# A change to a kernel

A Trainium2 kernel in raw Bass. Each change is traced through the code before it is run; then its result is given, and at the end why.

## The inputs

From the reference program:

~~~python
kernel_name = 'mk_conv_preact_d4_conv_nchw64_r2_4673d9'
~~~

The reference program's inputs, by name, type and shape:

~~~text
x: float32 [8, 32, 128, 128]
L0_conv_conv_w: float32 [32, 32, 3, 3]
L0_conv_conv_b: float32 [32]
L0_conv_bn_gamma: float32 [32]
L0_conv_bn_beta: float32 [32]
L0_conv_filt_x: float32 [1, 1, 3, 3]
L0_conv_filt_y: float32 [1, 1, 3, 3]
L1_conv_weight: float32 [32, 32, 3, 3]
L1_conv_bias: float32 [32]
L1_conv_op_w: float32 [81, 9]
L1_conv_op_b: float32 [81]
L2_conv_gate_w: float32 [1]
L2_conv_gate_b: float32 [1]
L3_conv_w1r: float32 [32, 32, 16, 16]
L3_conv_w1i: float32 [32, 32, 16, 16]
L3_conv_w2r: float32 [32, 32, 16, 16]
L3_conv_w2i: float32 [32, 32, 16, 16]
L3_conv_conv_w: float32 [32, 32, 3, 3]
L3_conv_conv_b: float32 [32]
~~~

## The kernel

This version passes the check below. Parts that the changes do not touch are left out, as marked.

~~~python
from contextlib import ExitStack
import concourse.bass as bass
from concourse import mybir
F32 = mybir.dt.float32
BF16 = mybir.dt.bfloat16
ALU = mybir.AluOpType
ACT = mybir.ActivationFunctionType
AX = mybir.AxisListType
B, C, H, W = 8, 32, 128, 128
P = 128
G = P // C
RB = H // G
PW = W + 2
PLANE = (H + 2) * PW
TAIL = 8
CR = 4
CHUNKS = RB // CR
SPAN = CR * PW
NPX = CR * W
TAPS = 9
STACKS = 3
COMBOS = 21
ITEMS = 2 * COMBOS
MODES = 16
KX = 2 * MODES
BIAS_ROWS = 3
PAIRS = [(0, 0), (1, 0), (2, 0), (0, 1), (1, 1), (0, 2)]
KROWS = BIAS_ROWS + TAPS * len(PAIRS)
GN_EPS = BN_EPS = 1e-5
MAG_EPS = 1e-6
TRING = 6
START = 1
NORM_SLOTS = ((14, 70), (143, 157))
EVAC_CREDIT = 1
TANH_CREDIT = 1
MIX_CREDIT = 2
SLOTS = CHUNKS * COMBOS
BATCH_ITEMS = 2 * SLOTS
LEAD = 2
QC = C // 4
CSPAN = (CR + 2) * PW
YPW = W + 4
CONST = {}
# ... lines 44 to 48 left out
NCONST = _at
def pool_item(i):
    if any(first <= i // 2 < last for first, last in NORM_SLOTS):
        return i % 2 == 1
    return i % 10 in (1, 4, 7)
# ... lines 54 to 58 left out
def stack_of(s):
    return s // 9 if s < 18 else 2
class Ticks:
    def __init__(self, eng, sem, base=0):
        self.eng, self.sem, self.base, self.n = eng, sem, base, 0
    def inc(self, ins):
        ins.then_inc(self.sem, 1)
        self.n += 1
        return ins
    def wait(self):
        self.eng.wait_ge(self.sem, START + self.base + self.n)
def four_layers(nc, x, conv0_w, conv0_b, bn_gamma, bn_beta, filt_x, filt_y, conv1_w, mix1_w, conv1_b, op_rows,
                gate_w, gate_b, w1r, w1i, w2r, w2i, conv3_w, conv3_b, consts, out):
    def dram(name, shape, dt=F32):
        return nc.dram_tensor(name, shape, dt, kind="Internal")
    PADDED = C * PLANE + TAIL
# ... lines 75 to 78 left out
    rows_dram = dram("rows_dram", (B, KROWS - BIAS_ROWS, H * PW), BF16)
# ... lines 80 to 85 left out
    def image_rows(t, b):
        flat = t.ap()[bass.ds(b, 1), 0:C * PLANE].rearrange("a (c h w) -> (a h) c w", c=C, w=PW)
        return flat
    def window(t, b, channels, first, n):
        planes = bass.AP(tensor=t, offset=0, ap=[[PADDED, B], [PLANE, channels], [RB * PW, G], [1, (RB - CR + 2) * PW + 2 + SPAN]])
        return planes[bass.ds(b, 1), :, :, bass.ds(first, n)].rearrange("a c g n -> (a c) g n")
    with ExitStack() as ctx:
        def sb(name, shape, dt=F32):
            return ctx.enter_context(nc.sbuf_tensor(name, shape, dt))
        def once(name):
            return ctx.enter_context(nc.semaphore(name))
        counted = []
        def sem(name):
            counted.append(once(name))
            return counted[-1]
        xh = sb("xh", [P, C, W])
        xn = sb("xn", [P, C, PW])
        tmp = sb("tmp", [P, C, W])
        ypb = sb("ypb", [P, C * YPW])
        stack = sb("stack", [P, 2, STACKS, G, SPAN])
        cstack = sb("cstack", [3 * C, G, CSPAN])
        norms = sb("norms", [P, 2, G, SPAN], BF16)
        ring = sb("ring", [P, TRING, 2 * NPX])
        lo = sb("lo", [P, 2, NPX])
        lo3 = sb("lo3", [P, NPX])
        sq = sb("sq", [P, NPX])
        k = sb("k", [P, NCONST])
        circ = sb("circ", [P, 8, P])
        opw = sb("opw", [P, COMBOS, P], BF16)
# ... lines 115 to 144 left out
        ps = ctx.enter_context(nc.psum_tensor("ps", [P, 8, NPX], F32))
        SUM, SIDE = 4, 6
        yp = ypb[:, :].rearrange("p (c w) -> p c w", c=C)
        z = ypb[:, 0:C * 2 * KX].rearrange("p (c r x) -> p c r x", c=C, r=2)
        stackf = stack[:, :, :, :, :].rearrange("p a s g n -> p (a s g n)")
        ringf = ring[:, :, :].rearrange("p a n -> p (a n)")
        stack0 = [stackf[0:3 * C, G * CSPAN * n:G * CSPAN * (n + 1)].rearrange("p (g n) -> p g n", g=G) for n in range(4)]
        op_in = stackf[0:KROWS, 0:COMBOS * P]
        shift = ringf[:, 4096:4096 + 5 * P].rearrange("p (a n) -> p a n", a=5)
        bst = ringf[:, 5120:5120 + B * CHUNKS * 6].rearrange("p (n s) -> p n s", s=6)
        op_rest = ringf[0:KROWS, 0:COMBOS * P]
        wm = stackf[:, 0:4 * C * 64].rearrange("p (r t o m) -> p r t o m", r=2, t=2, o=C)
        ys = ringf[:, 0:2048].rearrange("p (a b m) -> p a b m", a=8, b=B)
        v2 = stackf[0:KX, 0:C * B * 2 * MODES].rearrange("p (o b m) -> p o b m", o=C, b=B)
        v2b = xn[0:KX, :, :].rearrange("p c w -> p (c w)")[:, 0:C * 2 * MODES].rearrange("p (o m) -> p o m", o=C)
        u = ringf[:, 2048:4096].rearrange("p (m n) -> p m n", m=C // 2)
        xh2 = ypb[:, 0:C * W].rearrange("p (c w) -> p c w", c=C)
        tmp2 = stackf[:, C * B * 2 * MODES:C * B * 2 * MODES + C * W].rearrange("p (c w) -> p c w", c=C)
        def const(name, rows=P):
            a, b = CONST[name]
            return k[0:rows, a:b]
# ... lines 166 to 170 left out
            def __init__(self, name):
                self.stats, self.mean, self.dev, self.var, self.shifted, self.root, self.out = (
                    sem(f"{name}_{s}") for s in ("stats", "mean", "dev", "var", "shifted", "root", "out"))
        gn0, gn1, gn2, gn3 = Norm("gn0"), Norm("gn1"), Norm("gn2"), Norm("gn3")
        const_loaded, par_loaded, zero_ready, init_done, op_ready, filt_ready = (once(n) for n in (
            "const_loaded", "par_loaded", "zero_ready", "init_done", "op_ready", "filt_ready"))
        border_done = sem("border_done")
        step0, head_step, tail_step = sem("step0"), sem("head_step"), sem("tail_step")
        x_loaded, xn0_stored, conv0_mm, conv0_evac, conv0_stat = (sem(n) for n in ("x_loaded", "xn0_stored", "conv0_mm", "conv0_evac", "conv0_stat"))
        stack0_loaded = [sem(f"stack0_loaded{n}") for n in range(4)]
        y_stored = [sem("y_stored0"), sem("y_stored1")]
        bn_dev, bn_mat, bn_var, bn_sd, bn_ready = (once(n) for n in ("bn_dev", "bn_mat", "bn_var", "bn_sd", "bn_ready"))
        xh_loaded, y_loaded, bn_applied, relu_done, c5_mm, c3_mm, c3_sq, c5_used, c3_used = (sem(n) for n in (
# ... lines 184 to 187 left out
        stack_loaded, norms_loaded = [sem("stack_loaded0"), sem("stack_loaded1")], [sem("norms_loaded0"), sem("norms_loaded1")]
        spread_mm, tanh_done, prod_dve, prod_pool, mix_mm, sum_evac = (sem(n) for n in (
            "spread_mm", "tanh_done", "prod_dve", "prod_pool", "mix_mm", "sum_evac"))
# ... lines 191 to 200 left out
        out_stored = [sem("out_stored0"), sem("out_stored1")]
        def settle(eng):
            eng.nop(nofuse=True)
        block = ctx.enter_context(nc.Block())
        PARS = 14
        BORDERS = (2 * (2 * 2 + 1) + 4) * B
        HALF = CHUNKS // 2
        pool_items = sum(pool_item(n) for n in range(BATCH_ITEMS))
        dve_items = BATCH_ITEMS - pool_items
        LOAD_STACK = 16 * 4 * STACKS
        LOAD_CONV = 16 * 3
        X2_SLOT, NORM2_SLOT, GRAY_SLOT, ATT_SLOT = 14, 18, 31, 42
        NORM3_SLOT, DFT_SLOT = 50, 62
        BN_SLOT, RELU_SLOT, FILT_SLOT, FILT_STEP = 64, 71, 75, 8
        NORM1_SLOT, CHAN_SLOT = 141, 151
        NEXT_SLOT = 158
        @block.sync
        def _(sp):
            def rows_in(tile, image, loaded):
                rows = image.rearrange("a c h w -> (a h) c w")
                for h0 in (0, H // 2):
                    sp.dma_start(tile[h0:h0 + H // 2, :, :], rows[h0:h0 + H // 2]).then_inc(loaded, 16)
            def at(t, b):
                return t[bass.ds(b, 1)]
            def conv_window(dst, src, b, chunk, loaded):
                for dx in range(3):
                    sp.dma_start(dst[C * dx:C * dx + C, :, :], window(src, b, C, chunk * CR * PW + dx, CSPAN)).then_inc(loaded, 16)
            def layer1_chunk(b, chunk):
                par = chunk % 2
                for j in range(4 * STACKS):
                    s, q = divmod(j, 4)
                    dy, dx = divmod(min(j, 8), 3)
                    sp.dma_start(stack[C * q:C * q + C, par, s, :, :],
                                 window(pad1, b, C, (chunk * CR + dy) * PW + dx, SPAN)).then_inc(stack_loaded[par], 16)
                rows = rows_dram.ap()[bass.ds(b, 1)].rearrange("a k (g n) -> (a k) g n", g=G)
                sp.dma_start(norms[BIAS_ROWS:KROWS, par, :, :], rows[:, :, chunk * SPAN:chunk * SPAN + SPAN]).then_inc(norms_loaded[par], 16)
            sp.dma_start(k[:, :], consts[:, 0:NCONST]).then_inc(const_loaded, 16)
            sp.dma_start(ringf[:, 4096:4096 + 5 * P], consts[:, NCONST:NCONST + 5 * P]).then_inc(const_loaded, 16)
            for dst, src in ((op_in, op_rows), (w_mix[:, :, :], mix1_w), (w_conv[:, 0, :, :], conv0_w), (w_conv1[:, :, :], conv1_w),
                             (w_conv[:, 1, :, :], conv3_w), (bias[:, 0:1], conv0_b), (bias[:, 1:2], conv1_b), (bias[:, 2:3], conv3_b),
                             (gam[:, 0:C], bn_gamma.partition_broadcast(P)), (gam[:, C:2 * C], bn_beta.partition_broadcast(P)),
                             (fil[:, 0:TAPS], filt_x.partition_broadcast(P)), (fil[:, TAPS:], filt_y.partition_broadcast(P)),
# ... lines 243 to 246 left out
            for b in range(B):
# ... lines 248 to 252 left out
                                 rp[0:3, 0, :]).then_inc(border_done, 16)
                for pad in (pad0, pad1, pad3):
                    sp.dma_start(pad.ap()[b:b + 1, C * PLANE:PADDED], tmp[0:1, 0, 0:TAIL]).then_inc(border_done, 16)
                sp.dma_start(parts_dram.ap()[b:b + 1, 3 * PLANE:], rp[0:1, 0, 0:TAIL]).then_inc(border_done, 16)
            sp.wait_ge(border_done, START + 16 * BORDERS)
            sp.wait_ge(op_ready, 1)
            def store_padded0(b):
                sp.wait_ge(gn0.out, START + b + 1)
                sp.dma_start(image_rows(pad0, b)[1:H + 1], xn[:, :, :]).then_inc(xn0_stored, 16)
            def pass1(b, last):
                sp.wait_ge(xn0_stored, START + 16 * (b + 1))
                settle(sp)
                for chunk in range(CHUNKS):
# ... lines 266 to 278 left out
            for par in range(2):
                sp.wait_ge(y_stored[par], START + 16 * B * HALF)
            def load_y(h):
                rows_in(tmp, at(y_dram, h), y_loaded)
            def load_x(h):
                rows_in(xh, at(x, h), xh_loaded)
            def store_x1(h):
                sp.wait_ge(gn1.stats, START + h + 1)
                sp.dma_start(x1_dram[bass.ds(h, 1)].rearrange("a c h w -> (a h) c w"), xh[:, :, :]).then_inc(x1_stored, 16)
            def store_xn1(h):
                sp.wait_ge(gn1.out, START + h + 1)
                sp.dma_start(image_rows(pad1, h)[1:H + 1], xn[:, :, :]).then_inc(xn1_stored, 16)
            def store_norms(h):
                sp.wait_ge(norm_split, START + h + 1)
                own = parts_dram.ap()[bass.ds(h, 1), 0:3 * PLANE].rearrange("a (c h w) -> (a h) c w", c=3, w=PW)
                sp.dma_start(own[1:H + 1], rp[:, :, :]).then_inc(parts_stored, 16)
            def spread_norms(h):
# ... lines 296 to 298 left out
                for n, (_, part) in enumerate(PAIRS):
                    for dy in range(3):
                        r0 = TAPS * n + 3 * dy
                        first = part * PLANE + dy * PW
                        sp.dma_start(rows_dram.ap()[bass.ds(h, 1), r0:r0 + 3].rearrange("a k n -> (a k) n"),
                                     shifted[bass.ds(h, 1), :, first:first + H * PW].rearrange("a k n -> (a k) n")).then_inc(rows_stored, 16)
            def first_chunk(h):
                sp.wait_ge(xn1_stored, START + 16 * (h + 1))
# ... lines 307 to 317 left out
            def store_x3(t):
                sp.wait_ge(x3_done, START + 4 * (t + 1))
                sp.dma_start(x3_dram[bass.ds(t, 1)].rearrange("a c h w -> (a h) c w"), xh[:, :, :]).then_inc(x3_stored, 16)
# ... lines 321 to 339 left out
            def tail_steps(t, c, heads):
                if c == 5:
                    tail_loads(t, heads)
                if c == NORM3_SLOT:
                    store_x3(t)
                if c == DFT_SLOT:
                    store_xn3(t)
                if c >= FILT_SLOT - 5 and (c - FILT_SLOT + 5) % FILT_STEP == 0 and (c - FILT_SLOT + 5) // FILT_STEP < CHUNKS:
                    conv3_chunk(t, (c - FILT_SLOT + 5) // FILT_STEP)
            def head_steps(h, c):
                if c == NORM3_SLOT + 1:
                    sp.wait_ge(x3_done, START + 4 * (h - 1))
                    sp.wait_ge(x1_stored, START + 16 * h)
                    settle(sp)
                    load_y(h)
                if c == DFT_SLOT + 1:
                    sp.wait_ge(x3_stored, START + 16 * (h - 1))
                    sp.wait_ge(gn3.out, START + h - 1)
                    settle(sp)
                    load_x(h)
                if c == NORM1_SLOT + 1:
                    store_x1(h)
                if c == CHAN_SLOT - 1:
                    store_xn1(h)
                if c == CHAN_SLOT + 4:
                    store_norms(h)
                    spread_norms(h)
                if c == NEXT_SLOT:
                    sp.wait_ge(mix_mm, START + MIX_CREDIT + h * SLOTS - COMBOS)
                    first_chunk(h)
# ... lines 370 to 403 left out
            with sp.Fori(0, B // 2) as i:
# ... lines 405 to 409 left out
                for par, (xt, lt) in enumerate(((xh, tmp), (xh2, tmp2))):
                    sp.wait_ge(out_done, START + 8 * (2 * i + par + 1))
                    settle(sp)
                    sp.dma_start(out[bass.ds(2 * i + par, 1)].rearrange("a c h w -> (a h) c w"), xt[:, :, :]).then_inc(out_stored[par], 16)
            for par in range(2):
                sp.wait_ge(out_stored[par], START + 16 * B // 2)
        @block.tensor
        def _(pe):
# ... lines 418 to 422 left out
            def group_vars(gn, n):
# ... lines 424 to 426 left out
                m.then_inc(gn.var, 1)
            def conv(layer, tile, bank, done, rows=(0, 1, 2)):
                for dy in rows:
                    for g in range(G):
# ... lines 431 to 450 left out
            pass1(B - 1, True)
            pe.wait_ge(bn_dev, 1)
            pe.matmul(ps[:, 0, 0:1], const("same_o"), bagg[:, 0:1], start=True, stop=True).then_inc(bn_mat, 1)
            pe.wait_ge(bn_dev, 2)
            pe.matmul(ps[:, 1, 0:2 * C], const("quarter"), bexp[:, :], start=True, stop=True).then_inc(bn_mat, 1)
            pe.wait_ge(filt_ready, 1)
            pe.wait_ge(op_ready, 1)
            pe.wait_ge(bn_ready, 1)
            def filter5(h, n, d0, d1):
                if d0 == 0:
                    pe.wait_ge(relu_done, START + 4 * h + n // 2 + 1)
                    pe.wait_ge(c5_used, START + 8 * h + n)
                for d in range(d0, d1):
                    m = pe.matmul(ps[:, SIDE, :], circ[:, d, :], yp[:, 4 * n:4 * n + 4, 4 - d:4 - d + W], start=d == 0, stop=d == 4)
                if d1 == 5:
                    m.then_inc(c5_mm, 1)
            def filter3(h, n, d0, d1, after):
# ... lines 468 to 473 left out
                if d1 == 3:
                    m.then_inc(c3_mm, 1)
            def conv3_chunk(t, chunk, dy, head):
                if dy == 0:
                    pe.wait_ge(cstack_loaded, START + LOAD_CONV * (t * CHUNKS + chunk + 1))
                    if head is not None:
                        pe.wait_ge(c3_sq, START + 8 * head + chunk)
                    pe.wait_ge(conv3_evac, START + t * CHUNKS + chunk)
                conv(1, cstack, SIDE + 1, conv3_mm, (dy,))
# ... lines 483 to 502 left out
            def dft_columns(t):
# ... lines 504 to 511 left out
                m.then_inc(dftw_mm, 1)
            def head_steps(h, c, conv0):
                n, part = divmod(c - FILT_SLOT, FILT_STEP)
                if 0 <= n < 8 and part < 5:
                    if c == FILT_SLOT and conv0 is not None:
                        pe.wait_ge(dftw_copy, START + 3 * (h - 1))
                    filter5(h, n, part, part + 1)
                if 0 <= n < 8 and part >= 5:
                    filter3(h, n, part - 5, part - 4, None if conv0 is None else conv0 + n + 1)
                if c == NORM1_SLOT + 2:
                    pe.wait_ge(c5_used, START + 8 * (h + 1))
                    group_means(gn1, h)
                if c == NORM1_SLOT + 3:
                    group_vars(gn1, h)
            def tail_steps(t, c, head):
                if c == NORM2_SLOT + 5:
                    group_means(gn2, t)
                if c == NORM2_SLOT + 6:
                    group_vars(gn2, t)
                if c == GRAY_SLOT + 5:
                    blur(t)
                if c == GRAY_SLOT + 7:
                    sobel(t)
                if c == NORM3_SLOT + 5:
                    group_means(gn3, t)
                if c == NORM3_SLOT + 6:
                    group_vars(gn3, t)
                if c >= DFT_SLOT and (c - DFT_SLOT) % 2 == 0 and (c - DFT_SLOT) // 2 < 4:
                    dft_rows(t, (c - DFT_SLOT) // 2)
                if c == DFT_SLOT + 8:
                    dft_columns(t)
                n, part = divmod(c - FILT_SLOT, FILT_STEP)
                if 0 <= n < CHUNKS and part in (1, 2, 3):
                    conv3_chunk(t, n, part - 1, head)
            def layer1(b, tail, head):
                def spread(b, c, halves=(0, 1)):
                    chunk, s = divmod(c, COMBOS)
                    par = chunk % 2
                    if s == 0 and 0 in halves:
                        pe.wait_ge(norms_loaded[par], START + 16 * (b * HALF + chunk // 2 + 1))
                    for half in halves:
                        n = 2 * c + half
                        pe.wait_ge(tanh_done, START + b * BATCH_ITEMS + n)
                        settle(pe)
                        for e in range(2):
                            m = pe.matmul(ps[:, 2 * half + e, :], opw[:, s, :],
                                          norms[:, par, 2 * half + e, :].rearrange("p (r w) -> p r w", w=PW)[:, :, 0:W], start=True, stop=True)
                        m.then_inc(spread_mm, 1)
                def mix(c):
                    chunk, s = divmod(c, COMBOS)
                    par = chunk % 2
                    if s == 0:
                        pe.wait_ge(stack_loaded[par], START + LOAD_STACK * (b * HALF + chunk // 2 + 1))
                        pe.wait_ge(sum_evac, START + b * CHUNKS + chunk)
                        for n in range(STACKS):
                            for g in range(G):
                                pe.matmul(ps[C * g:C * g + C, SUM + par, :], w_conv1[:, n, :],
                                          stack[:, par, n, g, :].rearrange("p (r w) -> p r w", w=PW)[:, :, 0:W], start=n == 0, stop=False)
                    pool = sum(pool_item(n) for n in range(2 * c + 2))
                    pe.wait_ge(prod_dve, START + b * dve_items + 2 * c + 2 - pool)
                    pe.wait_ge(prod_pool, START + b * pool_items + pool)
                    for g in range(G):
                        m = pe.matmul(ps[C * g:C * g + C, SUM + par, :], w_mix[:, s, :],
                                      ring[:, (2 * c + g // 2) % TRING, NPX * (g % 2):NPX * (g % 2) + NPX], start=False, stop=s == COMBOS - 1)
                    m.then_inc(mix_mm, 1)
                if not tail:
                    for c in range(LEAD):
                        spread(b, c)
                for c in range(SLOTS):
                    for half in range(2):
                        if c + LEAD < SLOTS:
                            spread(b, c + LEAD, (half,))
                        elif head:
                            spread(b + 1, c + LEAD - SLOTS, (half,))
                        if head and half == 0:
                            head_steps(b + 1, c, (b - 1) * CHUNKS if tail else None)
                    if tail:
                        tail_steps(b - 1, c, b + 1 if head else None)
                    mix(c)
            for c in range(SLOTS):
                head_steps(0, c, None)
            layer1(0, False, True)
            with pe.Fori(1, B - 1) as b:
                layer1(b, True, True)
            layer1(B - 1, True, False)
# ... lines 597 to 639 left out
        def _(act):
            def rows_of(image, b, chunk):
                return image[bass.ds(b, 1)].rearrange("a c (g r) w -> g (a c) (r w)", g=G)[:, :, chunk * NPX:chunk * NPX + NPX]
# ... lines 643 to 653 left out
            def group_root(gn, n):
                act.wait_ge(gn.shifted, START + n + 1)
                nc.scalar.activation(rstd[:, :], sd[:, :], ACT.Sqrt).then_inc(gn.root, 1)
# ... lines 657 to 661 left out
            def gradient(h, n):
                act.wait_ge(c3_mm, START + 8 * h + n + 1)
                act.wait_ge(c3_used, START + 8 * h + n)
                nc.scalar.activation(sq[:, :], ps[:, SIDE + 1, :], ACT.Square).then_inc(c3_sq, 1)
            def squares(h, q):
                act.wait_ge(gn1.out, START + h + 1)
                nc.scalar.activation(tmp[:, QC * q:QC * q + QC, :], xn[:, QC * q:QC * q + QC, 1:W + 1], ACT.Square).then_inc(norm_sq, 1)
            def head_steps(h, c):
                if 0 <= c - RELU_SLOT < 4:
                    relu(h, c - RELU_SLOT)
                n, part = divmod(c - FILT_SLOT - FILT_STEP, FILT_STEP)
                if 0 <= n < 8 and part == 0:
                    gradient(h, n)
                if c == NORM1_SLOT + 4:
                    group_root(gn1, h)
                if 0 <= c - NORM1_SLOT - 9 < 4:
                    squares(h, c - NORM1_SLOT - 9)
                if c == CHAN_SLOT + 3:
                    act.wait_ge(norm_sum, START + 4 * (h + 1))
                    nc.scalar.activation(rn[:, :], r2[:, :], ACT.Sqrt).then_inc(norm_root, 1)
# ... lines 682 to 687 left out
            def tail_steps(t, c):
                if c == NORM2_SLOT + 7:
                    group_root(gn2, t)
                if c == NORM3_SLOT + 7:
                    group_root(gn3, t)
                if c == GRAY_SLOT + 6:
                    act.wait_ge(dog_mm, START + t + 1)
                    nc.scalar.copy(dog[:, 1:W + 1], ps[:, SIDE + 1, 0:W]).then_inc(dog_copy, 1)
                if c == GRAY_SLOT + 8:
                    act.wait_ge(sob_mm, START + t + 1)
                    nc.scalar.activation(r2[:, :], ps[:, SIDE, 0:W], ACT.Square)
                    nc.scalar.activation(rn[:, :], ps[:, SIDE + 1, 0:W], ACT.Square).then_inc(sob_sq, 1)
                if c == GRAY_SLOT + 9:
                    act.wait_ge(mag_sum, START + t + 1)
                    nc.scalar.activation(rn[:, :], ra[:, :], ACT.Sqrt).then_inc(mag_root, 1)
                    act.wait_ge(mag_root, START + t + 1)
                    nc.scalar.activation(r2[:, :], rn[:, :], ACT.Tanh, scale=gate_h[:, 0:1], bias=gate_h[:, 1:2]).then_inc(att_tanh, 1)
                if c > DFT_SLOT and (c - DFT_SLOT) % 2 == 1 and (c - DFT_SLOT) // 2 < 4:
                    n = (c - DFT_SLOT) // 2
                    act.wait_ge(dfth_mm, START + 4 * t + n + 1)
                    nc.scalar.copy(z[:, QC * n:QC * n + QC, :, :].rearrange("p c r x -> p (c r x)"), ps[:, SIDE, :]).then_inc(dfth_copy, 1)
                if c == RELU_SLOT:
                    act.wait_ge(dftw_mm, START + t + 1)
                    spectrum = ps[:, SIDE, 0:8 * 2 * MODES].rearrange("p (x r y) -> p r x y", x=8, r=2)
                    for n, (r, sign) in enumerate(((1, -1.0), (0, 1.0), (1, 1.0))):
                        nc.scalar.activation(cs[:, n, :, :, :, bass.ds(t, 1)].rearrange("p t x y b -> p (t x) (y b)"),
                                             spectrum[:, r, :, :], ACT.Copy, scale=sign).then_inc(dftw_copy, 1)
                n, part = divmod(c - FILT_SLOT, FILT_STEP)
                if 0 <= n < CHUNKS and part == 4:
                    conv3_out(t, n)
            def layer1(b, tail, head):
                def sum_out(b, chunk):
                    par = chunk % 2
                    act.wait_ge(mix_mm, START + MIX_CREDIT + b * SLOTS + (chunk + 1) * COMBOS)
                    act.wait_ge(l1_stored[par], START + 16 * (b * HALF + chunk // 2))
                    nc.scalar.activation(lo[:, par, :], ps[:, SUM + par, :], ACT.Identity, bias=bias[:, 1:2]).then_inc(sum_evac, 1)
                    act.wait_ge(sum_evac, START + EVAC_CREDIT + b * CHUNKS + chunk + 1)
                    act.dma_start(rows_of(l1_dram, b, chunk), lo[:, par, :]).then_inc(l1_stored[par], 16)
                for c in range(SLOTS):
                    for half in range(2):
                        n = 2 * c + half
                        act.wait_ge(spread_mm, START + b * BATCH_ITEMS + n + 1)
                        act.wait_ge(mix_mm, START + b * SLOTS + c)
                        nc.scalar.activation(ring[:, n % TRING, :], ps[:, 2 * half:2 * half + 2, :].rearrange("p a n -> p (a n)"),
                                             ACT.Tanh).then_inc(tanh_done, 1)
                    chunk, s = divmod(c, COMBOS)
                    if s == 3 and chunk:
                        sum_out(b, chunk - 1)
                    elif s == 3 and tail:
                        sum_out(b - 1, CHUNKS - 1)
                    if tail:
# ... lines 739 to 757 left out
            with act.Fori(0, B) as b:
                act.wait_ge(idfth_mm, START + 2 * b)
                nc.scalar.copy(v2b, v2[:, :, bass.ds(b, 1), :].rearrange("p o b m -> p (o b) m")).then_inc(slice_done, 1)
                for half in range(2):
                    act.wait_ge(idfth_mm, START + 2 * b + half + 1)
# ... lines 763 to 766 left out
        def product(eng, b, n):
            chunk, s, half = n // ITEMS, n % ITEMS // 2, n % 2
            par = chunk % 2
            eng.wait_ge(tanh_done, START + TANH_CREDIT + b * BATCH_ITEMS + n + 1)
            eng.wait_ge(stack_loaded[par], START + LOAD_STACK * (b * HALF + chunk // 2 + 1))
            pixels = stack[:, par, stack_of(s), 2 * half:2 * half + 2, :].rearrange("p g (r w) -> p (g r) w", w=PW)[:, :, 0:W]
            slot = ring[:, n % TRING, :].rearrange("p (r w) -> p r w", w=W)
            return eng.tensor_tensor(slot, slot, pixels, ALU.mult)
        @block.gpsimd
        def _(pool):
            for s in counted:
                pool.sem_inc(s, START)
            for s, credit in ((conv0_evac, EVAC_CREDIT), (conv0_stat, EVAC_CREDIT), (sum_evac, EVAC_CREDIT),
                              (tanh_done, TANH_CREDIT), (mix_mm, MIX_CREDIT)):
                pool.sem_inc(s, credit)
            nc.gpsimd.memset(powers[:, :], -0.5)
            nc.gpsimd.memset(bsm[:, 6:7], 0.0).then_inc(init_done, 1)
            pool.wait_ge(init_done, 1)
            def group_root(gn, n):
                pool.wait_ge(gn.shifted, START + n + 1)
                nc.gpsimd.tensor_tensor(rstd[:, :], sd[:, :], powers[:, :], ALU.pow).then_inc(gn.root, 1)
            def pass1(b, last):
                if not last:
                    group_root(gn0, b + 1)
            group_root(gn0, 0)
            with pool.Fori(0, B - 1) as b:
                pass1(b, False)
            pool.wait_ge(bn_var, 1)
            nc.gpsimd.tensor_tensor(rstd[:, :], sd[:, :], powers[:, :], ALU.pow).then_inc(bn_sd, 1)
            with pool.Fori(0, B) as b:
                for n in range(BATCH_ITEMS):
                    if pool_item(n):
                        product(nc.gpsimd, b, n).then_inc(prod_pool, 1)
        @block.vector
        def _(dve):
            def quarter(tile, q):
                return tile[:, QC * q:QC * q + QC, :]
# ... lines 804 to 821 left out
            GN_TICKS = 4
            def group_shift(gn, n):
                dve.wait_ge(gn.var, START + n + 1)
                nc.vector.tensor_scalar(sd[:, :], ps[:, SIDE, 0:C], GN_EPS, None, ALU.add).then_inc(gn.shifted, 1)
            def normalise(gn, n, q, t=None):
                if q == 0:
                    dve.wait_ge(gn.root, START + n + 1)
# ... lines 829 to 840 left out
            t = Ticks(dve, step0)
            t.inc(nc.vector.memset(opw[:, :, :], 0.0))
            t.wait()
            dve.wait_ge(const_loaded, 32)
            dve.wait_ge(par_loaded, 16 * PARS)
            nc.vector.tensor_scalar(gate_h[:, :], gate[:, :], 0.5, None, ALU.mult)
            parts = const("parts", KROWS)
            opf = opw[0:KROWS, :, :].rearrange("p s n -> p (s n)")
            t.inc(nc.vector.tensor_copy(opf, op_in))
            t.wait()
            t.inc(nc.vector.tensor_tensor(op_in, op_in, opf, ALU.subtract))
            t.wait()
            t.inc(nc.vector.tensor_scalar(op_rest, opf, parts[:, 0:1], None, ALU.mult))
            t.wait()
# ... lines 855 to 860 left out
            t.wait()
            nc.vector.memset(bsm[:, 1:2], 0.0).then_inc(op_ready, 1)
            t.inc(nc.vector.tensor_tensor(f3[:, :], fil[:, 0:TAPS], fil[:, TAPS:], ALU.subtract))
            t.inc(nc.vector.memset(f5[:, :, :], 0.0))
# ... lines 865 to 941 left out
            HEAD_TICKS, TAIL_TICKS = GN_TICKS + 5, 2 * GN_TICKS + 3
            def head_steps(h, c, t, first=False):
                if 0 <= c - BN_SLOT < 4:
                    q = c - BN_SLOT
                    if q == 0:
                        dve.wait_ge(y_loaded, START + 32 * (h + 1))
                    for ch in range(QC * q, QC * q + QC):
                        m = nc.vector.tensor_scalar(tmp[:, ch, :], tmp[:, ch, :], bn_a[:, ch:ch + 1], bn_b[:, ch:ch + 1], ALU.mult, ALU.add)
                    m.then_inc(bn_applied, 1)
                n, part = divmod(c - FILT_SLOT, FILT_STEP)
                if 0 <= n < 8 and part == 5:
                    if n == 0:
                        dve.wait_ge(xh_loaded, START + 32 * (h + 1))
                    dve.wait_ge(c5_mm, START + 8 * h + n + 1)
                    xs = xh[:, 4 * n:4 * n + 4, :].rearrange("p c w -> p (c w)")
                    nc.vector.tensor_tensor(xs, xs, ps[:, SIDE, :], ALU.add).then_inc(c5_used, 1)
                n, part = divmod(c - FILT_SLOT - FILT_STEP, FILT_STEP)
                if 0 <= n < 8 and part == 0:
                    dve.wait_ge(c3_sq, START + 8 * h + n + 1)
                    dve.wait_ge(c5_used, START + 8 * h + n + 1)
                    xs = xh[:, 4 * n:4 * n + 4, :].rearrange("p c w -> p (c w)")
                    nc.vector.tensor_tensor(xs, xs, sq[:, :], ALU.add).then_inc(c3_used, 1)
                if 0 <= n < 8 and n % 2 == 1 and part == 1:
                    dve.wait_ge(c3_used, START + 8 * h + n + 1)
                    group_stats(gn1, n // 2)
                if c == NORM1_SLOT + 2:
                    group_deviations(gn1, h, t)
                if c == NORM1_SLOT + 3:
                    group_shift(gn1, h)
                if 0 <= c - NORM1_SLOT - 4 < 4:
                    q = c - NORM1_SLOT - 4
                    if q == 0 and not first:
                        dve.wait_ge(xn3_stored, START + 48 * (h - 1))
                        dve.wait_ge(dfth_mm, START + 4 * (h - 1))
                    m = normalise(gn1, h, q, t)
                    if q == 3:
                        t.inc(m)
                        t.wait()
                        for col in (0, PW - 1):
                            m = nc.vector.memset(xn[:, :, col:col + 1], 0.0)
                        m.then_inc(gn1.out, 1)
                if c == CHAN_SLOT + 2:
                    dve.wait_ge(norm_sq, START + 4 * (h + 1))
                    for q in range(4):
                        nc.vector.tensor_reduce(r2[:, 32 * q:32 * q + 32], tmp[:, :, 32 * q:32 * q + 32].rearrange("p c w -> p w c"),
                                                AX.X, ALU.add).then_inc(norm_sum, 1)
                if c == CHAN_SLOT + 3:
                    dve.wait_ge(norm_root, START + h + 1)
                    dve.wait_ge(parts_stored, START + 16 * h)
                    nc.vector.tensor_copy(rp[:, 0, 1:W + 1], rn[:, :]).then_inc(head_step, 1)
                    t.n += 1
                    t.wait()
                    t.inc(nc.vector.tensor_tensor(ra[:, :], rn[:, :], rp[:, 0, 1:W + 1], ALU.subtract))
                    t.wait()
                    t.inc(nc.vector.tensor_copy(rp[:, 1, 1:W + 1], ra[:, :]))
                    t.wait()
                    nc.vector.tensor_tensor(r2[:, :], ra[:, :], rp[:, 1, 1:W + 1], ALU.subtract).then_inc(norm_split_in, 1)
                    dve.wait_ge(norm_split_in, START + h + 1)
                    nc.vector.tensor_copy(rp[:, 2, 1:W + 1], r2[:, :]).then_inc(norm_split, 1)
            def tail_steps(t_, c, t, heads):
                if 0 <= c - X2_SLOT < 4:
                    q = c - X2_SLOT
                    if q == 0:
                        dve.wait_ge(x1_loaded, START + 32 * (t_ + 1))
                        dve.wait_ge(l1_loaded, START + 32 * (t_ + 1))
                    nc.vector.tensor_tensor(quarter(xh, q), quarter(xh, q), quarter(tmp, q), ALU.add).then_inc(x2_done, 1)
                if 0 <= c - NORM2_SLOT - 1 < 4:
                    q = c - NORM2_SLOT - 1
                    dve.wait_ge(x2_done, START + 4 * t_ + q + 1)
                    group_stats(gn2, q)
                if c == NORM2_SLOT + 5:
                    group_deviations(gn2, t_, t)
                if c == NORM2_SLOT + 6:
                    group_shift(gn2, t_)
                if 0 <= c - NORM2_SLOT - 8 < 4:
                    q = c - NORM2_SLOT - 8
                    if q == 0:
                        dve.wait_ge(xn1_stored, START + 16 * heads)
                        dve.wait_ge(norm_sq, START + 4 * heads)
                    m = normalise(gn2, t_, q, t)
                    if q == 3:
                        m.then_inc(gn2.out, 1)
                if 0 <= c - GRAY_SLOT < 4:
                    q = c - GRAY_SLOT
                    dve.wait_ge(gn2.out, START + t_ + 1)
                    nc.vector.tensor_reduce(gray[:, 2 + 32 * q:34 + 32 * q], xn[:, :, 1 + 32 * q:33 + 32 * q].rearrange("p c w -> p w c"),
                                            AX.X, ALU.add).then_inc(gray_done, 1)
                if c == GRAY_SLOT + 8:
                    dve.wait_ge(sob_sq, START + t_ + 1)
                    nc.vector.scalar_tensor_tensor(out=ra[:, :], in0=r2[:, :], scalar=MAG_EPS, in1=rn[:, :], op0=ALU.add, op1=ALU.add).then_inc(mag_sum, 1)
                if c == GRAY_SLOT + 10:
                    dve.wait_ge(att_tanh, START + t_ + 1)
                    nc.vector.tensor_scalar(ra[:, :], r2[:, :], 0.5, 1.5, ALU.mult, ALU.add).then_inc(gain_done, 1)
                if 0 <= c - ATT_SLOT < 4:
                    q = c - ATT_SLOT
                    dve.wait_ge(gain_done, START + t_ + 1)
                    gain = ra[:, :].rearrange("p (a w) -> p a w", a=1).to_broadcast([P, QC, W])
                    nc.vector.tensor_tensor(quarter(tmp, q), xn[:, QC * q:QC * q + QC, 1:W + 1], gain, ALU.mult).then_inc(att_mul, 1)
                if 0 <= c - ATT_SLOT - 4 < 4:
                    q = c - ATT_SLOT - 4
                    dve.wait_ge(att_mul, START + 4 * t_ + q + 1)
                    nc.vector.tensor_tensor(quarter(xh, q), quarter(xh, q), quarter(tmp, q), ALU.add).then_inc(x3_done, 1)
                if 0 <= c - NORM3_SLOT - 1 < 4:
                    q = c - NORM3_SLOT - 1
                    dve.wait_ge(x3_done, START + 4 * t_ + q + 1)
                    group_stats(gn3, q)
                if c == NORM3_SLOT + 5:
                    group_deviations(gn3, t_, t)
                if c == NORM3_SLOT + 6:
                    group_shift(gn3, t_)
                if 0 <= c - NORM3_SLOT - 8 < 4:
                    q = c - NORM3_SLOT - 8
                    m = normalise(gn3, t_, q, t)
                    if q == 3:
                        t.inc(m)
                        t.wait()
                        nc.vector.tensor_copy(xn[:, :, 0:1], xn[:, :, W:W + 1])
                        nc.vector.tensor_copy(xn[:, :, PW - 1:PW], xn[:, :, 1:2]).then_inc(gn3.out, 1)
# ... lines 1060 to 1082 left out
            with dve.Fori(0, B // 2) as i:
                for par, (xt, lt) in enumerate(((xh, tmp), (xh2, tmp2))):
# ... lines 1085 to 1087 left out
                    for half in range(2):
                        dve.wait_ge(idftw_mm, START + 2 * b + half + 1)
                        for q in range(4):
                            def pick(tile):
                                return tile[:, 16 * half:16 * half + 16, :].rearrange("p (n q) w -> p n q w", q=4)[:, :, q, :]
                            g = ps[:, 4 + q, :].rearrange("p (n w) -> p n w", n=4)
                            nc.vector.tensor_tensor(pick(lt), pick(lt), g, ALU.mult).then_inc(out_mul, 1)
                            dve.wait_ge(out_mul, START + 8 * b + 4 * half + q + 1)
                            nc.vector.tensor_tensor(pick(xt), pick(xt), pick(lt), ALU.add).then_inc(out_done, 1)
def _by_column(w_oikk):
    import numpy as np
    return np.transpose(w_oikk, (3, 1, 2, 0)).reshape(3 * C, 3, C)
def _stacked(w_oikk):
    import numpy as np
    w = np.transpose(w_oikk.reshape(C, C, TAPS), (2, 1, 0))
    r = np.zeros((4, C, STACKS, C), w.dtype)
    for j in range(TAPS):
        r[j % 4, :, j // 4, :] = w[j]
    return r.reshape(P, STACKS, C)
def _constants():
    import numpy as np
    k = np.zeros((P, NCONST + 5 * P), np.float64)
    def put(name, a):
        lo, hi = CONST[name]
        k[:a.shape[0], lo:hi] = a
    h = np.arange(P)
    put("mean", np.full((P, P), 1.0 / (2 * H)))
    put("var", np.full((P, P), 1.0 / (H * W)))
    put("same_o", (h[:, None] % C == h[None, :] % C) / G)
    put("quarter", np.full((P, P), 1.0 / G))
    put("eye_o", (h[:, None] % C == np.arange(C)[None, :]) * 1.0)
    k[:, NCONST:] = np.concatenate([h[:, None] == (h[None, :] - a) % H for a in range(5)], 1) * 1.0
    ax = np.arange(5) - 2.0
    g = [np.exp(-(ax[:, None] ** 2 + ax[None, :] ** 2) / (2.0 * s * s)) for s in (1.0, 2.0)]
    k5 = (g[0] / g[0].sum() - g[1] / g[1].sum()) / C
    band = lambda col, r: sum(col[d] * (h[:, None] == h[None, :] + d - r) for d in range(len(col)))
    put("dog", np.concatenate([band(k5[:, d], 2) for d in range(5)], 1))
    sob = [(-1, -2, -1), (1, 2, 1), (-1, 0, 1), (-2, 0, 2), (-1, 0, 1)]
    put("sobel", np.concatenate([band(c, 1) for c in sob], 1))
    kx = np.concatenate([np.arange(MODES), np.arange(H - MODES, H)])
    th = 2 * np.pi * np.outer(h, kx) / H
    put("dft_h", np.concatenate([np.cos(th), -np.sin(th)], 1))
    ky = np.arange(MODES)
    tw = 2 * np.pi * np.outer(h, ky) / W
    put("dft_w", np.concatenate([np.cos(tw), -np.sin(tw), np.sin(tw), np.cos(tw)], 1))
    put("idft_h", np.concatenate([np.cos(th.T), np.sin(th.T)], 1))
    a = (np.where(ky == 0, 1.0, 2.0) / (H * W))[:, None]
    cw, sw = a * np.cos(tw.T), a * np.sin(tw.T)
    put("idft_w", np.tile(np.concatenate([cw, -sw, -sw, -cw], 0), (2, 1)))
    put("parts", np.array([[float(p == r) for p in range(3)] for r in range(BIAS_ROWS)]
                          + [[float(p == wp) for p in range(3)] for wp, _ in PAIRS for _ in range(TAPS)]))
    return k.astype(np.float32)
def kernel(**inputs):
    import numpy as np
    import concourse.bacc as _bacc
    from concourse.bass_utils import run_bass_kernel_spmd as _run
    v = {n: np.asarray(a) for n, a in inputs.items()}
    op_w, op_b = v["L1_conv_op_w"], v["L1_conv_op_b"]
    w1 = v["L1_conv_weight"].reshape(C, C, TAPS)
    op_rows = np.zeros((KROWS, COMBOS, 4, C), np.float32)
    mix = np.zeros((4, C, COMBOS, C), np.float32)
    for s in range(COMBOS):
        for q in range(4):
            if tap_pair(s, q) is None:
                continue
            j, kk = tap_pair(s, q)
            op_rows[:BIAS_ROWS, s, q, :] = op_b[TAPS * j + kk]
            for n in range(len(PAIRS)):
                op_rows[BIAS_ROWS + TAPS * n:BIAS_ROWS + TAPS * n + TAPS, s, q, :] = op_w[TAPS * j + kk][:, None]
            mix[q, :, s, :] = w1[:, :, kk]
    tile4 = lambda a: np.tile(a.reshape(C, 1), (G, 1))
    arrays = {
        "x": v["x"], "conv0_w": _by_column(v["L0_conv_conv_w"]), "conv0_b": tile4(v["L0_conv_conv_b"]),
        "bn_gamma": v["L0_conv_bn_gamma"], "bn_beta": v["L0_conv_bn_beta"],
        "filt_x": v["L0_conv_filt_x"].reshape(TAPS), "filt_y": v["L0_conv_filt_y"].reshape(TAPS),
        "conv1_w": _stacked(np.transpose(v["L1_conv_weight"], (1, 0, 2, 3))), "mix1_w": mix.reshape(P, COMBOS, C),
        "conv1_b": tile4(v["L1_conv_bias"]), "op_rows": op_rows.reshape(KROWS, COMBOS * P),
        "gate_w": v["L2_conv_gate_w"], "gate_b": v["L2_conv_gate_b"],
        "w1r": v["L3_conv_w1r"], "w1i": v["L3_conv_w1i"], "w2r": v["L3_conv_w2r"], "w2i": v["L3_conv_w2i"],
        "conv3_w": _by_column(v["L3_conv_conv_w"]), "conv3_b": tile4(v["L3_conv_conv_b"]), "consts": _constants(),
    }
    nc = _bacc.Bacc("TRN2", target_bir_lowering=False, num_devices=1)
    given, args = {}, []
    for name, a in arrays.items():
        a = np.ascontiguousarray(a)
        given["in_" + name] = a
        args.append(nc.dram_tensor("in_" + name, a.shape, mybir.dt.from_np(a.dtype), kind="ExternalInput").ap())
    args.append(nc.dram_tensor("out_0", (B, C, H, W), F32, kind="ExternalOutput").ap())
    four_layers(nc, *args)
    r = _run(nc, [given], core_ids=[0])
    return r.results[0]["out_0"]
~~~

## The check

Each version is built for the chip and then run in the instruction-level simulator with its race detector on. The run must end, and the outputs must be finite and agree with the reference within bounds. A version can fail by a data race, a semaphore race, a deadlock, NaN or inf, wrong values, a read of memory that it has not written, or a refusal by the build. The simulator fills memory that was never written with NaN and refuses most reads of bytes that still belong to an earlier tile.

## Change 1, to the kernel above

~~~diff
--- before.py
+++ after.py
@@ -33,6 +33,7 @@
 NORM_SLOTS = ((14, 70), (143, 157))
 EVAC_CREDIT = 1
 TANH_CREDIT = 1
+PROD_CREDIT = 2
 MIX_CREDIT = 2
 SLOTS = CHUNKS * COMBOS
 BATCH_ITEMS = 2 * SLOTS
@@ -104,7 +105,7 @@
         ypb = sb("ypb", [P, C * YPW])
         stack = sb("stack", [P, 2, STACKS, G, SPAN])
         cstack = sb("cstack", [3 * C, G, CSPAN])
-        norms = sb("norms", [P, 2, G, SPAN], BF16)
+        norms = sb("norms", [P, 2, G // 2, SPAN], BF16)
         ring = sb("ring", [P, TRING, 2 * NPX])
         lo = sb("lo", [P, 2, NPX])
         lo3 = sb("lo3", [P, NPX])
@@ -174,6 +175,7 @@
         gn0, gn1, gn2, gn3 = Norm("gn0"), Norm("gn1"), Norm("gn2"), Norm("gn3")
         const_loaded, par_loaded, zero_ready, init_done, op_ready, filt_ready = (once(n) for n in (
             "const_loaded", "par_loaded", "zero_ready", "init_done", "op_ready", "filt_ready"))
+        op_copied = once("op_copied")
         border_done = sem("border_done")
         step0, head_step, tail_step = sem("step0"), sem("head_step"), sem("tail_step")
         x_loaded, xn0_stored, conv0_mm, conv0_evac, conv0_stat = (sem(n) for n in ("x_loaded", "xn0_stored", "conv0_mm", "conv0_evac", "conv0_stat"))
@@ -207,6 +209,10 @@
         HALF = CHUNKS // 2
         pool_items = sum(pool_item(n) for n in range(BATCH_ITEMS))
         dve_items = BATCH_ITEMS - pool_items
+        def dve_before(n):
+            if n < 0:
+                return dve_before(n + BATCH_ITEMS) - dve_items
+            return sum(not pool_item(i) for i in range(n))
         LOAD_STACK = 16 * 4 * STACKS
         LOAD_CONV = 16 * 3
         X2_SLOT, NORM2_SLOT, GRAY_SLOT, ATT_SLOT = 14, 18, 31, 42
@@ -232,8 +238,10 @@
                     dy, dx = divmod(min(j, 8), 3)
                     sp.dma_start(stack[C * q:C * q + C, par, s, :, :],
                                  window(pad1, b, C, (chunk * CR + dy) * PW + dx, SPAN)).then_inc(stack_loaded[par], 16)
-                rows = rows_dram.ap()[bass.ds(b, 1)].rearrange("a k (g n) -> (a k) g n", g=G)
-                sp.dma_start(norms[BIAS_ROWS:KROWS, par, :, :], rows[:, :, chunk * SPAN:chunk * SPAN + SPAN]).then_inc(norms_loaded[par], 16)
+                rows = rows_dram.ap()[bass.ds(b, 1)].rearrange("a k (i e n) -> (a k) e i n", i=G // 2, e=2)
+                for e in range(2):
+                    sp.dma_start(norms[64 * e + BIAS_ROWS:64 * e + KROWS, par, :, :],
+                                 rows[:, e, :, chunk * SPAN:chunk * SPAN + SPAN]).then_inc(norms_loaded[par], 16)
             sp.dma_start(k[:, :], consts[:, 0:NCONST]).then_inc(const_loaded, 16)
             sp.dma_start(ringf[:, 4096:4096 + 5 * P], consts[:, NCONST:NCONST + 5 * P]).then_inc(const_loaded, 16)
             for dst, src in ((op_in, op_rows), (w_mix[:, :, :], mix1_w), (w_conv[:, 0, :, :], conv0_w), (w_conv1[:, :, :], conv1_w),
@@ -256,6 +264,7 @@
                 sp.dma_start(parts_dram.ap()[b:b + 1, 3 * PLANE:], rp[0:1, 0, 0:TAIL]).then_inc(border_done, 16)
             sp.wait_ge(border_done, START + 16 * BORDERS)
             sp.wait_ge(op_ready, 1)
+            sp.dma_start(opw[64:64 + KROWS, :, :], opw[0:KROWS, :, :]).then_inc(op_copied, 16)
             def store_padded0(b):
                 sp.wait_ge(gn0.out, START + b + 1)
                 sp.dma_start(image_rows(pad0, b)[1:H + 1], xn[:, :, :]).then_inc(xn0_stored, 16)
@@ -454,7 +463,7 @@
             pe.wait_ge(bn_dev, 2)
             pe.matmul(ps[:, 1, 0:2 * C], const("quarter"), bexp[:, :], start=True, stop=True).then_inc(bn_mat, 1)
             pe.wait_ge(filt_ready, 1)
-            pe.wait_ge(op_ready, 1)
+            pe.wait_ge(op_copied, 16)
             pe.wait_ge(bn_ready, 1)
             def filter5(h, n, d0, d1):
                 if d0 == 0:
@@ -548,14 +557,18 @@
                     chunk, s = divmod(c, COMBOS)
                     par = chunk % 2
                     if s == 0 and 0 in halves:
-                        pe.wait_ge(norms_loaded[par], START + 16 * (b * HALF + chunk // 2 + 1))
+                        pe.wait_ge(norms_loaded[par], START + 32 * (b * HALF + chunk // 2 + 1))
                     for half in halves:
                         n = 2 * c + half
-                        pe.wait_ge(tanh_done, START + b * BATCH_ITEMS + n)
+                        if pool_item((n - 2) % BATCH_ITEMS):
+                            pe.wait_ge(tanh_done, START + b * BATCH_ITEMS + n)
+                        else:
+                            pe.wait_ge(prod_dve, START + PROD_CREDIT + b * dve_items + dve_before(n - 1))
                         settle(pe)
                         for e in range(2):
-                            m = pe.matmul(ps[:, 2 * half + e, :], opw[:, s, :],
-                                          norms[:, par, 2 * half + e, :].rearrange("p (r w) -> p r w", w=PW)[:, :, 0:W], start=True, stop=True)
+                            m = pe.matmul(ps[:, 2 * half + e, :], opw[64 * e:64 * e + KROWS, s, :],
+                                          norms[64 * e:64 * e + KROWS, par, half, :].rearrange("p (r w) -> p r w", w=PW)[:, :, 0:W],
+                                          start=True, stop=True)
                         m.then_inc(spread_mm, 1)
                 def mix(c):
                     chunk, s = divmod(c, COMBOS)
@@ -568,7 +581,7 @@
                                 pe.matmul(ps[C * g:C * g + C, SUM + par, :], w_conv1[:, n, :],
                                           stack[:, par, n, g, :].rearrange("p (r w) -> p r w", w=PW)[:, :, 0:W], start=n == 0, stop=False)
                     pool = sum(pool_item(n) for n in range(2 * c + 2))
-                    pe.wait_ge(prod_dve, START + b * dve_items + 2 * c + 2 - pool)
+                    pe.wait_ge(prod_dve, START + PROD_CREDIT + b * dve_items + 2 * c + 2 - pool)
                     pe.wait_ge(prod_pool, START + b * pool_items + pool)
                     for g in range(G):
                         m = pe.matmul(ps[C * g:C * g + C, SUM + par, :], w_mix[:, s, :],
@@ -578,15 +591,14 @@
                     for c in range(LEAD):
                         spread(b, c)
                 for c in range(SLOTS):
-                    for half in range(2):
-                        if c + LEAD < SLOTS:
-                            spread(b, c + LEAD, (half,))
-                        elif head:
-                            spread(b + 1, c + LEAD - SLOTS, (half,))
-                        if head and half == 0:
-                            head_steps(b + 1, c, (b - 1) * CHUNKS if tail else None)
+                    if head:
+                        head_steps(b + 1, c, (b - 1) * CHUNKS if tail else None)
                     if tail:
                         tail_steps(b - 1, c, b + 1 if head else None)
+                    if c + LEAD < SLOTS:
+                        spread(b, c + LEAD)
+                    elif head:
+                        spread(b + 1, c + LEAD - SLOTS)
                     mix(c)
             for c in range(SLOTS):
                 head_steps(0, c, None)
@@ -727,9 +739,12 @@
                     for half in range(2):
                         n = 2 * c + half
                         act.wait_ge(spread_mm, START + b * BATCH_ITEMS + n + 1)
-                        act.wait_ge(mix_mm, START + b * SLOTS + c)
-                        nc.scalar.activation(ring[:, n % TRING, :], ps[:, 2 * half:2 * half + 2, :].rearrange("p a n -> p (a n)"),
-                                             ACT.Tanh).then_inc(tanh_done, 1)
+                        spread_out = ps[:, 2 * half:2 * half + 2, :].rearrange("p a n -> p (a n)")
+                        if pool_item(n):
+                            act.wait_ge(mix_mm, START + b * SLOTS + c)
+                            nc.scalar.activation(ring[:, n % TRING, :], spread_out, ACT.Tanh).then_inc(tanh_done, 1)
+                        else:
+                            nc.scalar.activation(spread_out, spread_out, ACT.Tanh).then_inc(tanh_done, 1)
                     chunk, s = divmod(c, COMBOS)
                     if s == 3 and chunk:
                         sum_out(b, chunk - 1)
@@ -771,13 +786,17 @@
             eng.wait_ge(stack_loaded[par], START + LOAD_STACK * (b * HALF + chunk // 2 + 1))
             pixels = stack[:, par, stack_of(s), 2 * half:2 * half + 2, :].rearrange("p g (r w) -> p (g r) w", w=PW)[:, :, 0:W]
             slot = ring[:, n % TRING, :].rearrange("p (r w) -> p r w", w=W)
-            return eng.tensor_tensor(slot, slot, pixels, ALU.mult)
+            if pool_item(n):
+                return eng.tensor_tensor(slot, slot, pixels, ALU.mult)
+            eng.wait_ge(mix_mm, START + b * SLOTS + n // 2)
+            weights = ps[:, 2 * half:2 * half + 2, :].rearrange("p a (r w) -> p (a r) w", w=W)
+            return eng.tensor_tensor(slot, weights, pixels, ALU.mult)
         @block.gpsimd
         def _(pool):
             for s in counted:
                 pool.sem_inc(s, START)
             for s, credit in ((conv0_evac, EVAC_CREDIT), (conv0_stat, EVAC_CREDIT), (sum_evac, EVAC_CREDIT),
-                              (tanh_done, TANH_CREDIT), (mix_mm, MIX_CREDIT)):
+                              (tanh_done, TANH_CREDIT), (prod_dve, PROD_CREDIT), (mix_mm, MIX_CREDIT)):
                 pool.sem_inc(s, credit)
             nc.gpsimd.memset(powers[:, :], -0.5)
             nc.gpsimd.memset(bsm[:, 6:7], 0.0).then_inc(init_done, 1)
~~~

### Trace

1. Hunks in order:
- `PROD_CREDIT = 2`: a new constant, used with semaphore `prod_dve`.
- `norms`: `[P,2,G,SPAN]` becomes `[P,2,G//2,SPAN]`, SBUF shrinks.
- `op_copied`: a new uncounted semaphore.
- `dve_before(n)`: counts DVE items below n.
- `layer1_chunk`: one norms DMA becomes two, to partitions 3:57 and 67:121, on `norms_loaded[par]`.
- SP copies `opw[0:57]` to `opw[64:121]`. PE waits `op_copied` in place of `op_ready`.
- `spread`: wait of 32 per chunk, `tanh_done` or `prod_dve` wait, matmuls of 57 rows at partition 0 or 64, PSUM banks 0–3.
- `mix`: `prod_dve` wait raised by 2.
- The PE loop: head and tail steps come before both halves of `spread`.
- ACT: DVE items get Tanh in place in PSUM; only pool items go to `ring`.
- `product`: DVE items read PSUM, write `ring`, and wait `mix_mm`.
- Pool adds the credit to `prod_dve`.

2. Do the new norms slices keep the group order? KROWS = 3 + 9·6 = 57, so rows 64+57 = 121 fit in 128. The source "(i e n)" with i=2, e=2 has n = 16640/4 = 4160, and chunk 7 ends at 7·520+520 = 4160. Group g = 2i+e. The matmul into bank `2 * half + e` reads `norms[64*e:..., par, half, :]`, which is i = half. The same group g lands in the same bank as before. Each DMA has shape [57,2,520] on both sides.

3. Who writes rows 64:67 of `norms` and rows 64:121 of `opw`? For `opw`, DVE zeroes all partitions, later builds rows 0:57, then `.then_inc(op_ready, 1)` after `t.wait()`. SP does `sp.wait_ge(op_ready, 1)`, then the copy, and PE does `pe.wait_ge(op_copied, 16)`. The full count of 16 means landed data, and the zeroing precedes the copy. `op_copied` comes from `once`, so it has no START, and 16 is right.
For `norms`, the initial fill is in unseen lines. The old matmul read all 128 partitions (`opw[:, s, :]` with `norms[:, par, ...]`), so rows 57:128 had to be finite already; a zero weight times NaN would have spoiled every output. Some fill therefore reaches 64:67. Whether its value there is 1, as bias rows need, is not printed. One whole-tile memset to 1 would serve, since `opw` was zero elsewhere; a fill of 0 with 1 only in rows 0:3 would lose the odd groups' bias. This stays a residual risk.

4. Norms counting: two DMAs give 32 per chunk, and the wait is `START + 32 * (b * HALF + chunk // 2 + 1)`. For b=0, chunk 0: 33; chunk 2: 65. Both DMAs of a chunk share a semaphore, but only the full sum is waited for. The printed reload at `NEXT_SLOT` waits `mix_mm` for the end of chunk 6 before rewriting parity 0, and those mixes follow that chunk's spreads in PE order. Other chunk reloads are not printed.

5. Is the PSUM reuse guarded? Item n uses the bank pair of item n−2. If n−2 is a pool item, ACT alone read it. The wait `START + b*BATCH_ITEMS + n` with credit 1 means n−1 tanhs done, items 0..n−2. If n−2 is a DVE item, `dve_before(n - 1)` counts DVE items 0..n−2, so product n−2 is complete.
First trips at b=0: n=0 tests item 334, 334%10=4, pool, value START. n=1 tests 335 (5, DVE), `dve_before(0)=0`, value START+2, met by the credit. n=2 tests item 0 (DVE): START+3. n=3 tests item 1 (pool): tanh START+3, two tanhs. In a middle trip, n=290 tests 288 in slot 144: 288%2=0, DVE, guarded by its product. At a batch wrap, n=1 waits all of the preceding batch's DVE products, item 335 included. `dve_before` with a negative argument is never reached, since n=0 takes the other branch.

6. Are the ring writes ordered? DVE waits `mix_mm >= START + b*SLOTS + n//2`; with credit 2 that is c−2 mixes, combos 0..c−3. Slot n%6 was last used by n−6, combo c−3. Closed by that line. Pool items keep ACT's old wait.

7. Operand rules: ACT Tanh reads and writes fp32 PSUM. DVE takes one PSUM and one SBUF input, within the limit of one PSUM tensor that the Trainium skill's PSUM page sets. Shapes are [P,8,128] for `slot`, `weights` and `pixels`. ACT, DVE and PE touch a bank pair in turn: `spread_mm` gates ACT, `tanh_done` gates DVE, step 5 gates PE.
The row tiles at 0 and 64 could run together in the array, and the same skill page forbids different row tiles in one bank at once. Here e=0 writes banks 0 and 2, e=1 banks 1 and 3, so they stay apart.

8. Can the new dependence deadlock? PE at slot c issues `spread(c+2)`, which may need `product` of combo c+1. That product needs c−1 mixes, combos up to c−2, and PE has issued mixes up to c−1. It needs tanh of combo c+1, whose spread was issued at slot c−1. No cycle arises in the main chain.
At batch wrap, slot 167 needs product 0 of batch b+1, which needs 166 mixes of batch b; 0..166 have been issued, so 167 are available.

9. Head and tail steps: does DVE block before the needed product? At 143, DVE `group_deviations` needs PE's means of 143; PE now issues head steps before `spread(145)`, so DVE passes and reaches product 144. At 144, `group_shift` needs PE's variances of slot 144, issued after `spread(145)`, which needs product 144 (item 288, DVE). With products ahead of steps inside a DVE slot this runs; with steps first it would be a cycle. The DVE `layer1` order is not printed. ACT's printed loop does Tanh first, then steps.
Same question for tail steps: slots 23 and 24, the same pattern, are inside NORM_SLOTS (14,70) and behave alike. Filter steps close more easily: DVE at part 5 needs `c5_mm` from PE's part 4, one slot earlier. ACT at 145 needs DVE's shift of 144, already past. PE's `sobel` at 38 needs ACT's copy at 37, whose tanh needs spread 37 from PE slot 35.

10. Removed waits: ACT's `mix_mm` wait for DVE items went to `product`, where the ring write now is. PE's `op_ready` wait is covered through `op_copied`. Both printed `prod_dve` waits carry the credit. Pool raises it early, and no wait mixes the credit with a DVE increment: at most START+2 exists before the first product.
At the end, PE leaves `layer1` only after `mix(167)`, which waits all products, so later bank use follows DVE's reads.

11. Weighing: every printed access is ordered and every count agrees. The riskiest new access is DVE's PSUM read against PE's next spread, closed by `START + PROD_CREDIT + b * dve_items + dve_before(n - 1)`. Among the points that rest on unseen lines are the fill value at rows 64:67 and the position of DVE's products within a slot. Neither shows a fault in print. The forecast is a pass, with a hang or wrong bias as the remaining ways to fail.

Verdict before the run: it passes the check (chance of passing: 80 in 100).

### Result

The version passed the check. It also gave the right result on a Trainium2 chip.

## Why change 1 passed

A near version deadlocked:

~~~text
DeadlockException: Deadlock detected!
simulate(): machine quiescent with 12 timeline(s) still parked — deadlock:
  Core 0: PE waits for DVE, DVE waits for PE.
  The program has branches, so an instruction said to be still to come may never run.
  Core 0: PE is stuck at I-4433 (EventSemaphore, just before kernel.py:567): prod_dve (Sem178) is 181 and must be >= 182. DVE I-19353 (TensorTensor, kernel.py:792) would add 1, but comes 7 instructions after I-19341, where DVE is stuck; 439 more instructions would add to it.
[cut]
~~~

From that version to this one (the hunks that bear on the fault; 9 others are left out):

~~~diff
--- before.py
+++ after.py
@@ -590,13 +592,12 @@
                         spread(b, c)
                 for c in range(SLOTS):
-                    for half in range(2):
-                        if c + LEAD < SLOTS:
-                            spread(b, c + LEAD, (half,))
-                        elif head:
-                            spread(b + 1, c + LEAD - SLOTS, (half,))
-                        if head and half == 0:
-                            head_steps(b + 1, c, (b - 1) * CHUNKS if tail else None)
+                    if head:
+                        head_steps(b + 1, c, (b - 1) * CHUNKS if tail else None)
                     if tail:
                         tail_steps(b - 1, c, b + 1 if head else None)
+                    if c + LEAD < SLOTS:
+                        spread(b, c + LEAD)
+                    elif head:
+                        spread(b + 1, c + LEAD - SLOTS)
                     mix(c)
             for c in range(SLOTS):
~~~

It could most easily have broken in PE's issue order. Before the change, PE's `spread` waited for `norms_loaded` and `tanh_done`, never directly for a DVE product. Now, where item n−2 is a DVE item, it waits for that product instead of `tanh_done`, so any PE work that DVE needs before that product must be issued first. PE's matmuls and DVE's instructions each start in program order, so a step placed behind such a wait cannot release it.

In the near version, `head_steps` stood after the half-0 `spread`. PE needed `prod_dve` at 182 = START 1 + PROD_CREDIT 2 + 179. For batch 0, `dve_before(289)` = 179, so n = 290: the half-0 spread of combo 145, issued at slot 143. It waits for product 288 of slot 144. The value 181 means that 286 was the last product done. DVE was 7 instructions short of the product, likely in `group_deviations(gn1, h, t)` at `NORM1_SLOT + 2` = 143. That step needs PE's `group_means(gn1, h)`, which was queued behind the stuck spread. The figure of 439 fits: 3 × 206 DVE products in the program, less 179.

In this version `head_steps(b + 1, c, ...)` and `tail_steps` precede `spread(b, c + LEAD)`. The means issue first, DVE passes, and product 288 follows.

The trace in hindsight. Step 9 decided it: "PE now issues head steps before `spread(145)`, so DVE passes". It left the DVE order inside a slot open. The near version's 181 shows product 286 done before the slot-143 step, so products come first, and the pass agrees.

Step 10 is false in "no wait mixes the credit with a DVE increment". Step 5's START+3 is the credit of 2 plus one DVE product. The credit is simply added early by Pool.

Step 2 is false in "Each DMA has shape [57,2,520]": `rows_dram` holds KROWS − BIAS_ROWS = 54 rows and the destination starts at `64 * e + BIAS_ROWS`, so both sides are [54,2,520], and they still agree.

Step 3's doubt about rows 64:67 rested on a left-out fill; the right values, in the simulator and on the chip, settle it. The sobel claim in step 9 rests on left-out lines. Step 11 calls the PSUM reuse riskiest; the run that failed broke on issue order.

To carry over. When a wait on one engine is moved from one producer to another, list what that producer needs from the waiting engine before the awaited instruction, and check that the waiting engine issues it ahead of the wait.
